# A change to a kernel

A Trainium2 kernel in raw Bass. Each change is traced through the code before it is run; then its result is given, and at the end why.

## The inputs

From the reference program:

~~~python
kernel_name = 'mk_metaformer_d2_conv_nhwc128_r2_41f5a6'
~~~

The reference program's inputs, by name, type and shape:

~~~text
x: float32 [1, 256, 256, 64]
L0_conv_mask: float32 [1, 256, 256]
L0_conv_ln_in_w: float32 [64]
L0_conv_ln_in_b: float32 [64]
L0_conv_w_ap: float32 [64, 64]
L0_conv_b_ap: float32 [64]
L0_conv_w_ag: float32 [64, 64]
L0_conv_b_ag: float32 [64]
L0_conv_w_bp: float32 [64, 64]
L0_conv_b_bp: float32 [64]
L0_conv_w_bg: float32 [64, 64]
L0_conv_b_bg: float32 [64]
L0_conv_ln_out_w: float32 [64]
L0_conv_ln_out_b: float32 [64]
L0_conv_w_z: float32 [64, 64]
L0_conv_b_z: float32 [64]
L0_conv_w_g: float32 [64, 64]
L0_conv_b_g: float32 [64]
L0_ffn_W: float32 [64, 64]
L0_ffn_V: float32 [64, 64]
L0_ffn_gamma: float32 [64]
L0_ffn_beta: float32 [64]
L1_conv_mask: float32 [1, 256, 256]
L1_conv_w_ap: float32 [64, 64]
L1_conv_b_ap: float32 [64]
L1_conv_w_ag: float32 [64, 64]
L1_conv_b_ag: float32 [64]
L1_conv_w_bp: float32 [64, 64]
L1_conv_b_bp: float32 [64]
L1_conv_w_bg: float32 [64, 64]
L1_conv_b_bg: float32 [64]
L1_conv_w_g: float32 [64, 64]
L1_conv_b_g: float32 [64]
L1_conv_w_z: float32 [64, 64]
L1_conv_b_z: float32 [64]
L1_conv_ln_in_w: float32 [64]
L1_conv_ln_in_b: float32 [64]
L1_conv_ln_out_w: float32 [64]
L1_conv_ln_out_b: float32 [64]
L1_ffn_router_w: float32 [64, 8]
L1_ffn_router_b: float32 [8]
L1_ffn_expert_w: float32 [8, 64, 64]
L1_ffn_expert_b: float32 [8, 64]
~~~

## The kernel

This version passes the check below. Parts that the changes do not touch are left out, as marked.

~~~python
from contextlib import ExitStack
import numpy as np
import concourse.bass as bass
from concourse import mybir
F32 = mybir.dt.float32
BF16 = mybir.dt.bfloat16
I32 = mybir.dt.int32
ALU = mybir.AluOpType
ACT = mybir.ActivationFunctionType
AX = mybir.AxisListType
P = 128
N = 256
C = 64
H = 2
R = 4
# ... lines 16 to 20 left out
E = 8
class Scope(ExitStack):
# ... lines 23 to 25 left out
    def sb(self, name, shape, dt=F32):
        return self.enter_context(self.nc.sbuf_tensor(f"{self.tag}_{name}", shape, dt))
    def ps(self, name, shape=(P, 512), dt=F32):
        return self.enter_context(self.nc.psum_tensor(f"{self.tag}_{name}", list(shape), dt))
# ... lines 30 to 39 left out
def constants(nc, ident, ones3, numbers):
    with Scope(nc, "cst") as m:
        made, rows_made = m.sem("made"), m.sem("rows_made")
        with nc.Block() as block:
# ... lines 44 to 50 left out
            def _(pool):
                pool.memset(ident[:], 0.0).then_inc(made, 1)
                pool.memset(numbers[:], -0.5).then_inc(made, 1)
# ... lines 54 to 80 left out
def prepare_weights(nc, tag, weight, bias3, blocks, gain, offset, ident):
    width = len(blocks) * H * C
    with Scope(nc, tag) as m:
# ... lines 84 to 89 left out
        zeroed, loaded, rows, summed, step = (m.sem(n) for n in ("zeroed", "loaded", "rows", "summed", "step"))
        n_loads = len(blocks) * H * 4 + 2 * H
        cuts = [(at, min(at + 512, width)) for at in range(0, width, 512)]
        with nc.Block() as block:
            @block.sync
            def _(sp):
                sp.wait_ge(zeroed, 3)
# ... lines 97 to 113 left out
            def _(dve):
                dve.memset(weight[:], 0.0).then_inc(zeroed, 1)
                dve.memset(bias_rows[:], 0.0).then_inc(zeroed, 1)
                dve.memset(offset_rows[:], 0.0).then_inc(zeroed, 1)
                dve.memset(bias3[:], 0.0).then_inc(step, 1)
                dve.wait_ge(loaded, 16 * n_loads)
                dve.wait_ge(zeroed, 3)
# ... lines 121 to 130 left out
                for q in range(3):
# ... lines 132 to 134 left out
                    if q < 2:
                        dve.tensor_tensor(bias_rows[:], bias_rows[:], part[q][:], ALU.subtract).then_inc(step, 1)
                        at += 1
                        dve.wait_ge(step, at)
                cols = bias3.shape[1]
                for q in range(3):
                    ins = dve.tensor_copy(bias3[32 * q:32 * q + 32, :], part[q][32 * q:32 * q + 32, 0:cols])
                ins.then_inc(step, 1)
        center_weights(nc, tag + "c", [weight[:]], ident, folded)
PLAIN = (1.0, 1e-5)
DOUBLE = (1.0 + 1e-5, 1e-11)
MEASURES = 2
def layer_norm(m, tiles, kind, numbers):
    stats = m.sb("ln_stats", [P, tiles, 6])
    moments = m.sb("ln_moments", [P, tiles, 2])
    var = [m.sb(f"ln_var{q}", [P, tiles]) for q in range(2)]
# ... lines 151 to 159 stand in the diff
            ins = dve.bn_aggr(moments[:, k, :], stats[:, k, :])
        ins.then_inc(counted, 1)
        dve.wait_ge(counted, n * MEASURES + 2)
        dve.tensor_scalar(var[q][:], moments[:, :, 1], *kind, ALU.mult, ALU.add).then_inc(var_made, 1)
# ... lines 164 to 170 stand in the diff
            unit(t * 4 + j, t, j, 3)
    for j in range(4):
        unit(G - 4 + j, G // 4 - 1, j, 3 - j)
def quads_peeled(eng, unit):
    for j in range(4):
        unit(j, 0, j, 3, j > 0)
    with eng.Fori(1, G // 4 - 1) as t:
        for j in range(4):
            unit(t * 4 + j, t, j, 3, True)
    for j in range(4):
        unit(G - 4 + j, G // 4 - 1, j, 3 - j, True)
def conv_project(nc, tag, x, mask, w, a_res, b_dram, gate_dram, ident, ones3, numbers):
    W_COLS = 10 * C
    PER = BLK // R
    PIECE = C // CH // PER
    B_STORED = 16 * H * PER
    with Scope(nc, tag) as m:
        weight = m.sb("weight", [P, W_COLS])
        bias3 = m.sb("bias3", [P, W_COLS], BF16)
        prepare_weights(nc, tag + "p", weight, bias3,
                        [(w["w_ag"], w["b_ag"]), (w["w_bg"], w["b_bg"]), (w["w_ap"], w["b_ap"]),
                         (w["w_bp"], w["b_bp"]), (w["w_g"], w["b_g"])], w["ln_in_w"], w["ln_in_b"],
                        ident)
        mask_sb = m.sb("mask", [P, H, N])
        b_stage = m.sb("b_stage", [P, 2, H, C // CH, BLK, CH])
        xs = [m.sb(f"x{q}", [P, H, R, C]) for q in range(4)]
        xn = [m.sb(f"xn{q}", [P, R, H, C]) for q in range(2)]
        zt = [m.sb(f"zt{q}", [P, R * P]) for q in range(2)]
# ... lines 199 to 205 stand in the diff
        mask_in = m.sem("mask_in")
        x_in = [m.sem(f"x_in{q}") for q in range(4)]
        xn_made, xt_made, zt_made = m.sem("xn_made"), m.sem("xt_made"), m.sem("zt_made")
        v_made, sig_made, prod_made, g_made, gs_made = (
            m.sem(n) for n in ("v_made", "sig_made", "prod_made", "g_made", "gs_made"))
        gs_stored = [m.sem(f"gs_stored{q}") for q in range(2)]
        a_made, b_made = m.sem("a_made"), m.sem("b_made")
        b_stored = [m.sem(f"b_stored{q}") for q in range(2)]
        with nc.Block() as block:
            @block.sync
            def _(sp):
                sp.dma_start(mask_sb[:], mask).then_inc(mask_in, 16)
                sp.sem_inc(xn_made, 4)
                for buf in range(2):
                    sp.sem_inc(b_stored[buf], B_STORED)
                def load(n, j):
                    sp.wait_ge(xn_made, n + 1)
                    sp.dma_start(xs[j][:], x[:, :, bass.ds(n * R, R), :]).then_inc(x_in[j], 16)
# ... lines 224 to 250 left out
            def _(dve):
                dve.sem_inc(prod_made, R)
                dve.sem_inc(a_made, 1)
                dve.sem_inc(b_made, 1)
                def measure(n, t, j):
                    dve.wait_ge(x_in[j], 16 * (t + 1))
                    find_variances(dve, n, j % 2, [xs[j][:, h, i, :] for h in range(H) for i in range(R)])
                def rescale(n, j):
                    dve.wait_ge(known, n + 1)
                    dve.tensor_tensor(xn[j % 2][:].rearrange("p i h c -> p h i c"), xs[j][:],
                                      over(rstd[j % 2][:].rearrange("p (h i) -> p h i", h=H), C),
# ... lines 262 to 266 left out
                measure(0, 0, 0)
                measure(1, 0, 1)
                rescale(0, 0)
                measure(2, 0, 2)
                def unit(u, t, j, ahead):
                    if ahead:
                        rescale(u + 1, (j + 1) % 4)
                    for i in range(R):
# ... lines 275 to 279 left out
                        if i == 1 and ahead > 2:
                            measure(u + 3, t + (j + 3) // 4, (j + 3) % 4)
                quads(dve, unit)
            @block.gpsimd
            def _(pool):
                find_scales(pool, 0, 0)
                find_scales(pool, 1, 1)
                find_scales(pool, 2, 0)
# ... lines 288 to 300 left out
                def unit(u, j, ahead, buf, row):
                    mask_rows(u, 0, buf, row)
                    if ahead > 2:
                        find_scales(pool, u + 3, (j + 3) % 2)
# ... lines 305 to 317 left out
            def _(pe):
# ... lines 319 to 324 left out
                def project(u, q, i):
                    tokens = zt[q][:, i * P:(i + 1) * P]
# ... lines 327 to 333 left out
                    pe.matmul(pv[i][:], tokens, weight[:, 0:8 * C], start=False, stop=True).then_inc(v_made, 1)
                    ins = pe.matmul(pg[q][:, i * 2 * C:(i + 1) * 2 * C], tokens, weight[:, 8 * C:],
# ... lines 336 to 339 left out
                def unit(u, t, j, ahead):
                    for i in range(R):
                        if i == 2 and ahead:
# ... lines 343 to 346 left out
            def _(act):
                act.sem_inc(gs_made, 2)
                act.sem_inc(gs_stored[0], 16)
                act.sem_inc(gs_stored[1], 16)
                def take(n, q):
                    act.wait_ge(xt_made, n + 1)
                    act.activation(zt[q][:], tp[q][:], ACT.Copy).then_inc(zt_made, 1)
                take(0, 0)
                def unit(u, t, j, ahead):
                    q = j % 2
                    for i in range(R):
                        if i == 3 and ahead:
# ... lines 359 to 371 left out
def conv_combine(nc, tag, x, w, a_res, b_dram, gate_dram, out, ident, ones3, numbers):
    TI = P
    TILES = [(h, ih) for h in range(H) for ih in range(N // TI)]
    STEPS = 16
    SR = TI // STEPS
    SC = C // STEPS
    SUBS = SC // CH
    PAIRS = SR // 2
    ROUNDS = len(TILES) + 1
    last_step = len(TILES) * STEPS - 1
    rows = [t.rearrange("p h i c -> p (h i) c") for t in (x, gate_dram, out)]
    with Scope(nc, tag) as m:
        weight = m.sb("weight", [P, H * C])
        bias3 = m.sb("bias3", [P, C], BF16)
        prepare_weights(nc, tag + "p", weight, bias3, [(w["w_z"], w["b_z"])], w["ln_out_w"], w["ln_out_b"], ident)
        ptile = [m.sb(f"p{q}", [P, TI, C]) for q in range(2)]
        bch = [m.sb(f"bch{q}", [P, H, P, CH]) for q in range(SUBS)]
# ... lines 389 to 395 stand in the diff
        b_in = [m.sem(f"b_in{j}") for j in range(SUBS)]
        chunk_used, p_made = m.sem("chunk_used"), m.sem("p_made")
        x_in = [m.sem(f"x_in{q}") for q in range(2)]
        g_in = [m.sem(f"g_in{q}") for q in range(2)]
        pn_made, pt_made, pt_copied, o_made, gated, added, stored = (
            m.sem(n) for n in ("pn_made", "pt_made", "pt_copied", "o_made", "gated", "added", "stored"))
        def rounds(eng, body):
            for r in range(ROUNDS):
                for q in range(2):
                    body(r, 0, q, q == 0, False)
                with eng.Fori(1, STEPS // 2 - 1) as t:
                    for q in range(2):
                        body(r, t, q, False, False)
                for q in range(2):
                    body(r, STEPS // 2 - 1, q, False, q == 1)
# ... lines 411 to 414 left out
        def behind(part, r, t, q, first):
            if r > 0 and not (r == 1 and first):
                half = t + (r - 1) * (STEPS // 2) - (1 - q)
                part(half * 2 + 1 - q, half, 1 - q, r - 2 if first else r - 1)
# ... lines 419 to 426 left out
        def slot(n, tile, i=None):
            at = (n - tile * STEPS) * SR
            return bass.ds(at, SR) if i is None else bass.ds(at + i, 1)
        with nc.Block() as block:
            @block.sync
            def _(sp):
                sp.sem_inc(chunk_used, SUBS)
                def body(r, t, q, first, last):
# ... lines 435 to 443 left out
            def _(pe):
                pe.sem_inc(pt_made, 1)
# ... lines 446 to 464 left out
                def project(n, half, q, tile):
                    pe.wait_ge(pt_copied, n + 1)
                    pe.wait_ge(gated, n + 1)
                    pe.matmul(po[q][:], ones3[:], bias3[:].unsqueeze(1).to_broadcast([P, SR, C]),
                              start=True, stop=True)
                    for j in range(PAIRS):
                        ins = pe.matmul(po[q][:, j * 2 * C:(j + 1) * 2 * C], pt[:, j * P:(j + 1) * P], weight[:],
                                        start=False, stop=True, skip_group_check=True)
                    ins.then_inc(o_made, 1)
                def body(r, t, q, first, last):
                    if r < len(TILES):
                        add_up(r, t * 2 + q, q)
                    behind(project, r, t, q, first)
# ... lines 478 to 481 left out
            def _(dve):
                dve.sem_inc(gated, 2)
                def measure(n, half, q, tile):
                    dve.wait_ge(p_made, (tile + 1) * STEPS + 2)
                    find_variances(dve, n, q, [ptile[tile % 2][:, slot(n, tile, i), :] for i in range(SR)])
                def scale(n, half, q, tile):
                    dve.wait_ge(known, n + 1)
                    dve.wait_ge(pt_made, n + 1)
                    dve.tensor_tensor(pn[:], ptile[tile % 2][:, slot(n, tile), :], over(rstd[q][:], C),
                                      ALU.mult).then_inc(pn_made, 1)
                def gate(n, half, q, tile):
# ... lines 493 to 495 left out
                    dve.tensor_tensor(flat, po[q][:], flat, ALU.mult).then_inc(gated, 1)
                def body(r, t, q, first, last):
                    before(measure, r, t, q, last)
                    now(scale, r, t, q)
                    behind(gate, r, t, q, first)
# ... lines 501 to 503 left out
            def _(pool):
                def rescaling(n, half, q, tile):
                    find_scales(pool, n, q)
                def add(n, half, q, tile):
                    pool.wait_ge(gated, n + 3)
                    pool.wait_ge(x_in[q], (half + 1) * 16)
                    at = ptile[tile % 2][:, slot(n, tile), :]
                    pool.tensor_tensor(at, at, gs[q][:], ALU.add).then_inc(added, 1)
                def body(r, t, q, first, last):
                    before(rescaling, r, t, q, last)
                    behind(add, r, t, q, first)
# ... lines 515 to 517 left out
            def _(act):
                act.sem_inc(p_made, 2)
                def fetch_gate(n, q):
                    act.dma_start(gs[q][:], rows[1][:, bass.ds(n * SR, SR), :]).then_inc(g_in[q], 16)
                fetch_gate(0, 0)
                fetch_gate(1, 1)
                def take_sums(r, s, q):
                    n = s + r * STEPS
                    act.wait_ge(chunk_used, (n + 2) * SUBS)
                    act.activation(ptile[r % 2][:, :, bass.ds(s * SC, SC)].rearrange("p i c -> p c i"),
                                   psum[q][:].rearrange("p (c i) -> p c i", c=SC), ACT.Copy).then_inc(p_made, 1)
                def take_flipped(n, half, q, tile):
                    act.wait_ge(pt_made, n + 2)
                    act.activation(pt[:], tp[q][:], ACT.Copy).then_inc(pt_copied, 1)
                    act.dma_start(ptile[tile % 2][:, slot(n, tile), :],
                                  rows[0][:, bass.ds(n * SR, SR), :]).then_inc(x_in[q], 16)
                def store(n, half, q, tile):
                    act.wait_ge(added, n + 1)
                    act.dma_start(rows[2][:, bass.ds(n * SR, SR), :],
# ... lines 537 to 539 left out
                def body(r, t, q, first, last):
                    if first:
                        behind(store, r, t, q, first)
                        if 2 <= r < len(TILES):
                            act.wait_ge(stored, 16 * STEPS * (r - 1))
                    if r < len(TILES):
                        take_sums(r, t * 2 + q, q)
                    now(take_flipped, r, t, q)
                    if not first:
                        behind(store, r, t, q, first)
                rounds(act, body)
                at_end(store)
                act.wait_ge(stored, 16 * (last_step + 1))
def scan_input(nc, tag, x, w_t, gamma, beta, wx, scale, shift, ident, numbers):
    with Scope(nc, tag) as m:
        weight = m.sb("weight", [P, P])
        average = m.sb("average", [P, P])
        gamma_col, beta_col = m.sb("gamma", [P, 1]), m.sb("beta", [P, 1])
# ... lines 558 to 564 stand in the diff
        inv = m.sb("inv", [P, 1])
        tp = [m.ps(f"tp{q}") for q in range(2)]
        po = [m.ps(f"po{q}") for q in range(2)]
        pm = m.ps("pm")
        pm2 = m.ps("pm2")
        x_in = [m.sem(f"x_in{q}") for q in range(4)]
        w_in, zeroed, w_made = m.sem("w_in"), m.sem("zeroed"), m.sem("w_made")
        xn_made, xt_made, zt_made, o_made, wx_made, counted = (
            m.sem(n) for n in ("xn_made", "xt_made", "zt_made", "o_made", "wx_made", "counted"))
        end = m.sem("end")
        inv_made = m.sem("inv_made")
        averaged = m.sem("averaged")
        with nc.Block() as block:
            @block.sync
            def _(sp):
                sp.wait_ge(zeroed, 1)
# ... lines 581 to 586 left out
            def _(dve):
                dve.memset(weight[:], 0.0).then_inc(zeroed, 1)
        center_weights(nc, tag + "c", [weight[:]], ident, po)
        with nc.Block() as block:
            @block.sync
            def _(sp):
                sp.sem_inc(xn_made, 4)
                with sp.Fori(0, G // 4) as t:
                    for j in range(4):
                        n = t * 4 + j
                        sp.wait_ge(xn_made, n + 1)
                        sp.dma_start(xs[j][:], x[:, :, bass.ds(n * R, R), :]).then_inc(x_in[j], 16)
            @block.vector
            def _(dve):
# ... lines 601 to 611 left out
                def measure(n, t, j):
                    dve.wait_ge(x_in[j], 16 * (t + 1))
                    find_variances(dve, n, j % 2, [xs[j][:, h, i, :] for h in range(H) for i in range(R)])
                def rescale(n, j):
                    dve.wait_ge(known, n + 1)
                    dve.tensor_tensor(xn[j % 2][:].rearrange("p i h c -> p h i c"), xs[j][:],
                                      over(rstd[j % 2][:].rearrange("p (h i) -> p h i", h=H), C),
                                      ALU.mult).then_inc(xn_made, 1)
                def count(u):
                    dve.wait_ge(wx_made, u + 3)
                    dve.bn_stats(batch[:, bass.ds(u, 1), :], wx[:, :, bass.ds(u * R, R)]).then_inc(counted, 1)
                measure(0, 0, 0)
                measure(1, 0, 1)
                rescale(0, 0)
                measure(2, 0, 2)
                def unit(u, t, j, ahead):
                    if ahead:
                        rescale(u + 1, (j + 1) % 4)
                    if ahead > 2:
                        measure(u + 3, t + (j + 3) // 4, (j + 3) % 4)
                    count(u)
                quads(dve, unit)
                dve.wait_ge(counted, G)
# ... lines 635 to 638 left out
                dve.tensor_tensor(diff[:], moments[:, 0:1], means[:], ALU.subtract).then_inc(end, 1)
# ... lines 640 to 651 left out
                dve.tensor_tensor(shift[:], beta_col[:], diff[:], ALU.subtract).then_inc(end, 1)
            @block.gpsimd
            def _(pool):
                find_scales(pool, 0, 0)
                find_scales(pool, 1, 1)
                find_scales(pool, 2, 0)
                def unit(u, t, j, ahead):
                    if ahead > 2:
                        find_scales(pool, u + 3, (j + 3) % 2)
                quads(pool, unit)
                pool.wait_ge(end, 2 * H + 6)
                pool.tensor_tensor(inv[:], inv[:], numbers[:], ALU.pow).then_inc(inv_made, 1)
            @block.tensor
            def _(pe):
# ... lines 666 to 673 left out
                def unit(u, t, j, ahead):
# ... lines 675 to 677 left out
                    pe.matmul(po[q][:], weight[:], zt[q][:], start=True, stop=True).then_inc(o_made, 1)
                    if ahead:
# ... lines 680 to 686 left out
            def _(act):
                act.sem_inc(wx_made, 2)
                def take(n, q):
                    act.wait_ge(xt_made, n + 1)
                    act.activation(zt[q][:], tp[q][:], ACT.Copy).then_inc(zt_made, 1)
                take(0, 0)
                def unit(u, t, j, ahead):
                    q = j % 2
                    act.wait_ge(o_made, u + 1)
                    act.activation(wx[:, :, bass.ds(u * R, R)].rearrange("p s i -> p i s"),
                                   po[q][:].rearrange("p (i s) -> p i s", i=R), ACT.Copy).then_inc(wx_made, 1)
                    if ahead:
                        take(u + 1, 1 - q)
                quads(act, unit)
def scan(nc, tag, v_t, wx, scale, shift, y_dram):
    STEPS = 64
# ... lines 703 to 708 left out
    with Scope(nc, tag) as m:
# ... lines 710 to 720 left out
        v_in, zeroed, started, product, summed, y_made, ends_made, check, counted, again_made = (
            m.sem(n) for n in ("v_in", "zeroed", "started", "product", "summed", "y_made", "ends_made", "check",
                               "counted", "again_made"))
        seen = m.sem("seen")
# ... lines 725 to 738 left out
        def sweeps(eng, run, sets_flag=False):
# ... lines 740 to 742 left out
            with eng.If(flag > 0):
                with eng.Fori(1, CHUNKS) as k:
                    eng.wait_ge(again_made, k)
                    eng.sem_inc(seen, 1)
# ... lines 747 to 749 left out
                    if sets_flag:
                        with eng.If(more < 1):
                            eng.sem_inc(again_made, 1)
        with nc.Block() as block:
            @block.tensor
            def _(pe):
                pe.wait_ge(v_in, 16 * H)
                pe.wait_ge(zeroed, 4)
# ... lines 758 to 769 left out
                def run(sweep):
# ... lines 771 to 773 left out
                    pe.matmul(pc[0:1, 0:1], worst[:], ones_col[:], start=True, stop=True).then_inc(counted, 1)
                sweeps(pe, run)
            @block.vector
            def _(dve):
                dve.memset(vt[:], 0.0).then_inc(zeroed, 1)
                dve.memset(start[:], 0.0).then_inc(zeroed, 1)
                dve.memset(found[:], 0.0).then_inc(zeroed, 1)
                dve.memset(ones_col[:], 1.0).then_inc(zeroed, 1)
# ... lines 782 to 797 left out
                dve.wait_ge(zeroed, 4)
# ... lines 799 to 803 left out
                def run(sweep):
# ... lines 805 to 812 left out
                    dve.tensor_tensor(ends[:], found[:], start[:], ALU.subtract).then_inc(check, 1)
# ... lines 814 to 820 left out
                    dve.wait_ge(counted, sweep + 1)
# ... lines 822 to 824 left out
            def _(act):
                act.sem_inc(stored[0], 16 * SH)
                act.sem_inc(stored[1], 16 * SH)
# ... lines 828 to 843 left out
            def _(sp):
                sp.wait_ge(zeroed, 1)
# ... lines 846 to 855 left out
                def run(sweep):
# ... lines 857 to 859 left out
                    sp.sem_inc(seen, 1)
                sweeps(sp, run)
def add_scan(nc, tag, x, y_dram, out, ident):
    GB = BLK // R
    with Scope(nc, tag) as m:
        yb = [m.sb(f"y{q}", [P, P, BLK]) for q in range(2)]
        xs = [m.sb(f"x{q}", [P, H, R, C]) for q in range(4)]
        tp = [m.ps(f"tp{q}") for q in range(2)]
        y_in = [m.sem(f"y_in{q}") for q in range(2)]
        x_in = [m.sem(f"x_in{q}") for q in range(4)]
        stored = [m.sem(f"stored{q}") for q in range(4)]
        flipped, added, y_used = m.sem("flipped"), m.sem("added"), m.sem("y_used")
        with nc.Block() as block:
            @block.sync
            def _(sp):
                with sp.Fori(0, G // 4) as t:
                    for j in range(4):
                        sp.wait_ge(stored[j], (t + 1) * 16)
                        sp.dma_start(xs[j][:], x[:, :, bass.ds((t * 4 + j) * R, R), :]).then_inc(x_in[j], 16)
            @block.gpsimd
            def _(pool):
                pool.sem_inc(y_used, 2)
# ... lines 882 to 887 left out
            def _(pe):
                with pe.Fori(0, NB // 2) as b2:
                    for buf in range(2):
                        pe.wait_ge(y_in[buf], (b2 + 1) * 16)
                        for g in range(GB):
# ... lines 893 to 897 left out
                            if g == GB - 1:
                                pe.wait_ge(flipped, n + 1)
                                pe.sem_inc(y_used, 1)
            @block.vector
            def _(dve):
                dve.sem_inc(added, 2)
                with dve.Fori(0, G // 4) as t:
                    for j in range(4):
                        n = t * 4 + j
                        dve.wait_ge(x_in[j], (t + 1) * 16)
                        dve.wait_ge(flipped, n + 1)
                        at = xs[j][:].rearrange("p h i c -> p i h c")
# ... lines 910 to 912 left out
            def _(act):
                for j in range(4):
                    act.sem_inc(stored[j], 16)
                with act.Fori(0, G // 4) as t:
                    for j in range(4):
                        n = t * 4 + j
                        act.wait_ge(added, n + 3)
                        act.dma_start(out[:, :, bass.ds(n * R, R), :], xs[j][:]).then_inc(stored[j], 16)
                for j in range(4):
                    act.wait_ge(stored[j], 16 * (G // 4 + 1))
def experts(nc, tag, x, router_w, router_b, expert_w, expert_b, out, ident, ones3, numbers):
    T = H * R
    FAR = 1e30
    F16 = mybir.dt.float16
    with Scope(nc, tag) as m:
        router = m.sb("router", [P, H * E])
        router3 = m.sb("router3", [P, E], BF16)
        router_rows = m.sb("router_rows", [P, E])
        part = m.sb("part", [P, 3, E], BF16)
        expert = m.sb("expert", [P, E, P])
        expert_bias = m.sb("expert_bias", [T * E, R, P])
        spread = m.sb("spread", [P, R, E, P], F16)
        twice = m.sb("twice", [P, T * E])
        rank = m.sb("rank", [P, E])
        xs = [m.sb(f"x{q}", [P, H, R, C]) for q in range(4)]
        xn = m.sb("xn", [P, R, H, C])
# ... lines 939 to 945 stand in the diff
        work = m.sb("work", [P, T, E])
        top = m.sb("top", [P, 2, T])
        pick = m.sb("pick", [P, T])
# ... lines 949 to 955 stand in the diff
        tp = m.ps("tp")
        tb = m.ps("tb")
        pr = m.ps("routing")
        pl, pw = pr[:, 0:T * E], pr[:, P:2 * P]
        pb = [m.ps(f"spread{q}") for q in range(2)]
        po = [m.ps(f"po{q}") for q in range(2)]
        zeroed, loaded, made = (m.sem(n) for n in ("zeroed", "loaded", "made"))
        n_loads = H + 3 + H * E + T
# ... lines 964 to 970 stand in the diff
                    sp.dma_start(router_rows[32 * q:32 * q + 1, :], router_b.unsqueeze(0)).then_inc(loaded, 16)
                for h in range(H):
                    for e in range(E):
                        sp.dma_start(expert[h * C:(h + 1) * C, e, h * C:(h + 1) * C], expert_w[e]).then_inc(loaded, 16)
                    for i in range(R):
                        at = (i * H + h) * E
# ... lines 977 to 983 stand in the diff
                ins.then_inc(zeroed, 1)
                dve.tensor_tensor(twice[:], ident[:, 0:C], ident[:, C:2 * C], ALU.add).then_inc(made, 1)
                dve.wait_ge(made, 1)
                by_tile = twice[:].rearrange("p (i h e) -> p i e h", h=H, e=E)
                for i in range(R):
                    ins = dve.tensor_copy(spread[:, i].rearrange("p e (h c) -> p e h c", h=H), over(by_tile[:, i], C))
                ins.then_inc(made, 1)
                dve.wait_ge(loaded, 16 * n_loads)
                at = 2
                for q in range(3):
                    dve.tensor_copy(part[:, q, :], router_rows[:]).then_inc(made, 1)
                    at += 1
                    dve.wait_ge(made, at)
                    if q < 2:
                        dve.tensor_tensor(router_rows[:], router_rows[:], part[:, q, :], ALU.subtract).then_inc(made, 1)
                        at += 1
                        dve.wait_ge(made, at)
                for q in range(3):
                    ins = dve.tensor_copy(router3[32 * q:32 * q + 32, :], part[32 * q:32 * q + 32, q, :])
                ins.then_inc(made, 1)
        center_weights(nc, tag + "c", [router[:], expert[:].rearrange("p a c -> p (a c)")], ident, po)
        x_in = [m.sem(f"x_in{q}") for q in range(4)]
        xn_made, xt_made, xt_copied, l_made, y_copied, y_turned = (
            m.sem(n) for n in ("xn_made", "xt_made", "xt_copied", "l_made", "y_copied", "y_turned"))
        gap_made, share_made, w_made, w_turned, w_copied, w_split, spread_made, xe_made, o_made, out_made, route = (
            m.sem(n) for n in ("gap_made", "share_made", "w_made", "w_turned", "w_copied", "w_split", "spread_made",
# ... lines 1010 to 1013 left out
        with nc.Block() as block:
            @block.sync
            def _(sp):
                sp.sem_inc(out_made, 4)
                with sp.Fori(0, G // 4) as t:
                    for j in range(4):
                        n = t * 4 + j
                        sp.wait_ge(out_made, n + 1)
                        sp.dma_start(xs[j][:], x[:, :, bass.ds(n * R, R), :]).then_inc(x_in[j], 16)
            @block.vector
            def _(dve):
                def measure(n, t, j):
                    dve.wait_ge(x_in[j], 16 * (t + 1))
                    find_variances(dve, n, j % 2, [xs[j][:, h, i, :] for h in range(H) for i in range(R)])
                def choose(n, part):
# ... lines 1029 to 1033 left out
                    def rank_them():
                        return dve.tensor_tensor(work[:], work[:], rank[:].unsqueeze(1).to_broadcast([P, T, E]),
# ... lines 1036 to 1048 left out
                    if part == 2:
                        after(5)
                        dve.tensor_tensor(first[:], work[:], over(pick[:], E), ALU.is_ge).then_inc(route, 1)
                        after(6)
                        dve.scalar_tensor_tensor(logit[:], first[:], -FAR, logit[:], ALU.mult, ALU.add
# ... lines 1054 to 1056 left out
                    if part == 3:
                        after(8)
                        dve.tensor_tensor(gap[:], top[:, 1, :], top[:, 0, :], ALU.subtract).then_inc(gap_made, 1)
                        candidates(top[:, 1, :]).then_inc(route, 1)
                        after(9)
                        rank_them().then_inc(route, 1)
                    if part == 4:
                        after(10)
                        dve.tensor_reduce(pick[:], work[:], AX.X, ALU.max).then_inc(route, 1)
                        after(11)
                        dve.tensor_tensor(second[:], work[:], over(pick[:], E), ALU.is_ge).then_inc(route, 1)
                    if part == 5:
                        after(12)
                        dve.wait_ge(share_made, n + 1)
                        dve.tensor_tensor(first[:], first[:], over(share[:, 0, :], E), ALU.mult).then_inc(route, 1)
                        dve.tensor_tensor(second[:], second[:], over(share[:, 1, :], E), ALU.mult).then_inc(route, 1)
                        after(14)
# ... lines 1074 to 1087 stand in the diff
                    dve.tensor_tensor(xe[e % 2][:], pb[e % 2][:], xt[j][:], ALU.mult).then_inc(xe_made, 1)
                def finish(n, t, j):
                    dve.wait_ge(y_turned, n + 2)
                    dve.wait_ge(stored[j], (t + 1) * 16)
                    dve.tensor_tensor(outs[j][:].rearrange("p h i c -> p i h c"),
                                      tb[:].rearrange("p (i h c) -> p i h c", i=R, h=H),
                                      xs[j][:].rearrange("p h i c -> p i h c"), ALU.add).then_inc(out_made, 1)
                dve.sem_inc(xe_made, 2)
                measure(0, 0, 0)
# ... lines 1097 to 1115 stand in the diff
            def _(pool):
                def rescale(n, j):
                    find_scales(pool, n, j % 2)
                    pool.wait_ge(known, n + 1)
                    pool.wait_ge(xt_made, n + 1)
# ... lines 1121 to 1131 stand in the diff
                for j in range(4):
                    act.sem_inc(stored[j], 16)
                def take(n, j):
                    act.wait_ge(xt_made, n + 2)
                    act.activation(xt[j][:], tp[:], ACT.Copy).then_inc(xt_copied, 1)
                def take_outputs(n, j):
                    act.wait_ge(o_made, n + 1)
                    act.wait_ge(y_turned, n + 1)
                    act.activation(yt[:], po[j % 2][:], ACT.Copy).then_inc(y_copied, 1)
                def weigh(n):
# ... lines 1142 to 1147 stand in the diff
                act.sem_inc(y_copied, 2)
# ... lines 1149 to 1154 stand in the diff
                    if ahead > 1:
                        take(u + 2, (j + 2) % 4)
                    if ahead:
# ... lines 1158 to 1163 stand in the diff
                for j in range(4):
                    act.wait_ge(stored[j], 16 * (G // 4 + 1))
            @block.tensor
            def _(pe):
                pe.sem_inc(xt_made, 1)
                pe.sem_inc(xe_used, 2)
                def flip(n):
                    pe.wait_ge(xn_made, n + 1)
                    pe.wait_ge(xt_copied, n + 1)
                    for i in range(R):
                        ins = pe.transpose(tp[:, i * P:(i + 1) * P], xn[:, i].rearrange("p h c -> p (h c)"), ident[:])
                    ins.then_inc(xt_made, 1)
                def rate(n, j):
                    pe.matmul(pl, ones3[:], router3[:].unsqueeze(1).to_broadcast([P, T, E]), start=True, stop=True)
                    pe.wait_ge(xt_copied, n + 2)
                    for i in range(R):
                        ins = pe.matmul(pl[:, i * H * E:(i + 1) * H * E], xt[j][:, i * P:(i + 1) * P], router[:],
                                        start=False, stop=True, skip_group_check=True)
                    ins.then_inc(l_made, 1)
                def turn_shares(n):
                    pe.wait_ge(w_made, n + 1)
# ... lines 1185 to 1191 stand in the diff
                                        start=True, stop=True)
# ... lines 1193 to 1199 stand in the diff
                    if e == 0:
                        pe.wait_ge(y_copied, u + 1)
                    pe.matmul(po[q][:], expert[:, e, :], xe[e % 2][:], start=e == 0, stop=True,
                              skip_group_check=e > 0).then_inc(xe_used, 1)
                    if e == E - 1:
                        pe.wait_ge(xe_used, (u + 1) * E + 2)
                        pe.sem_inc(o_made, 1)
                def turn_outputs(n):
                    pe.wait_ge(y_copied, n + 3)
                    pe.wait_ge(out_made, n + 4)
                    for i in range(R):
# ... lines 1211 to 1216 stand in the diff
                flip(1)
                turn_shares(0)
                spread_out(0, 0, 0)
                rate(1, 1)
                def unit(u, t, j, ahead, behind):
                    q = j % 2
                    for e in range(E):
                        if e + 1 < E:
                            spread_out(u, q, e + 1)
                        elif ahead:
                            spread_out(u + 1, 1 - q, 0)
                        if e == 1 and behind:
                            turn_outputs(u - 1)
                        if e == 2 and ahead > 1:
# ... lines 1231 to 1237 stand in the diff
                            add_bias(q)
                quads_peeled(pe, unit)
                turn_outputs(G - 1)
CONV = ["ln_in_w", "ln_in_b", "w_ap", "b_ap", "w_ag", "b_ag", "w_bp", "b_bp", "w_bg", "b_bg", "ln_out_w",
        "ln_out_b", "w_z", "b_z", "w_g", "b_g"]
def build(nc, a, out):
    def scratch(name, shape):
        return nc.dram_tensor(name, shape, F32, kind="Internal").ap()
    b_dram = scratch("b_scratch", [H, C // CH, P, H, RB, BLK, CH])
    gate_dram = scratch("gate_scratch", [P, H, N, C])
    t0 = scratch("after_conv0", [P, H, N, C])
    y_dram = scratch("scan_scratch", [P, NB, P, BLK])
    t1 = scratch("after_scan", [P, H, N, C])
    t2 = scratch("after_conv1", [P, H, N, C])
    with ExitStack() as s:
        ident = s.enter_context(nc.sbuf_tensor("ident", [P, P], F32))
        ones3 = s.enter_context(nc.sbuf_tensor("ones3", [P, P], BF16))
        numbers = s.enter_context(nc.sbuf_tensor("numbers", [P, 1], F32))
        constants(nc, ident, ones3, numbers)
        for layer, (x, y) in enumerate([(a["x"], t0), (t1, t2)]):
            w = {k: a[f"L{layer}_conv_{k}"] for k in CONV}
            with nc.sbuf_tensor(f"a_res{layer}", [P, H, C, N], F32) as a_res:
                conv_project(nc, f"cp{layer}", x, a[f"L{layer}_conv_mask"], w, a_res, b_dram, gate_dram, ident,
                             ones3, numbers)
                conv_combine(nc, f"cc{layer}", x, w, a_res, b_dram, gate_dram, y, ident, ones3, numbers)
            if layer == 0:
                with nc.sbuf_tensor("wx", [P, P, N], F32) as wx, nc.sbuf_tensor("bn_scale", [P, 1], F32) as scale, \
                        nc.sbuf_tensor("bn_shift", [P, 1], F32) as shift:
                    scan_input(nc, "si", t0, a["L0_ffn_W_t"], a["L0_ffn_gamma"], a["L0_ffn_beta"], wx, scale, shift,
                               ident, numbers)
                    scan(nc, "sc", a["L0_ffn_V_t"], wx, scale, shift, y_dram)
                add_scan(nc, "as", t0, y_dram, t1, ident)
        experts(nc, "ex", t2, a["L1_ffn_router_w"], a["L1_ffn_router_b"], a["L1_ffn_expert_w"],
                a["L1_ffn_expert_b"], out, ident, ones3, numbers)
def kernel(**inputs):
# ... lines 1273 to 1275 left out
    for name, value in inputs.items():
# ... lines 1277 to 1281 left out
        elif name in ("L0_ffn_W", "L0_ffn_V"):
            name, v = name + "_t", v.T
# ... lines 1284 to 1291 left out
~~~

## The check

Each version is built for the chip and then run in the instruction-level simulator with its race detector on. The run must end, and the outputs must be finite and agree with the reference within bounds. A version can fail by a data race, a semaphore race, a deadlock, NaN or inf, wrong values, a read of memory that it has not written, or a refusal by the build. The simulator fills memory that was never written with NaN and refuses most reads of bytes that still belong to an earlier tile.

## Change 1, to the kernel above

~~~diff
--- before.py
+++ after.py
@@ -151,9 +151,14 @@
     rstd = [m.sb(f"ln_rstd{q}", [P, tiles]) for q in range(2)]
     counted, var_made, known, seen = (m.sem(n) for n in ("ln_counted", "ln_var_made", "ln_known", "ln_seen"))
     def find_variances(dve, n, q, tokens):
+        take_stats(dve, tokens, 0)
+        finish_variances(dve, n, q)
+    def take_stats(dve, tokens, first):
         for k, tile in enumerate(tokens):
-            ins = dve.bn_stats(stats[:, k, :], tile)
-        ins.then_inc(counted, 1)
+            ins = dve.bn_stats(stats[:, first + k, :], tile)
+        if first + len(tokens) == tiles:
+            ins.then_inc(counted, 1)
+    def finish_variances(dve, n, q):
         dve.wait_ge(counted, n * MEASURES + 1)
         dve.sem_inc(seen, 1)
         for k in range(tiles):
@@ -164,7 +169,7 @@
     def find_scales(pool, n, q):
         pool.wait_ge(var_made, n + 1)
         pool.tensor_tensor(rstd[q][:], var[q][:], numbers[:, 0:1].to_broadcast([P, tiles]), ALU.pow).then_inc(known, 1)
-    return find_variances, find_scales, rstd, known
+    return find_variances, find_scales, rstd, known, (take_stats, finish_variances)
 def quads(eng, unit):
     with eng.Fori(0, G // 4 - 1) as t:
         for j in range(4):
@@ -199,7 +204,7 @@
         sig = m.sb("sig", [P, R, 4 * C])
         prod = m.sb("prod", [P, R, 2, H, C])
         gs = [m.sb(f"gs{q}", [P, H, R, C]) for q in range(2)]
-        find_variances, find_scales, rstd, known = layer_norm(m, H * R, DOUBLE, numbers)
+        find_variances, find_scales, rstd, known, _ = layer_norm(m, H * R, DOUBLE, numbers)
         tp = [m.ps(f"tp{q}") for q in range(2)]
         pg = [m.ps(f"pg{q}") for q in range(2)]
         pv = [m.ps(f"pv{i}") for i in range(R)]
@@ -389,7 +394,7 @@
         gs = [m.sb(f"g{q}", [P, SR, C]) for q in range(2)]
         pn = m.sb("pn", [P, SR, C])
         pt = m.sb("pt", [P, PAIRS * P])
-        find_variances, find_scales, rstd, known = layer_norm(m, SR, PLAIN, numbers)
+        find_variances, find_scales, rstd, known, _ = layer_norm(m, SR, PLAIN, numbers)
         psum = [m.ps(f"sum{q}") for q in range(2)]
         tp = [m.ps(f"tp{q}") for q in range(2)]
         po = [m.ps(f"po{q}") for q in range(2)]
@@ -558,7 +563,7 @@
         xs = [m.sb(f"x{q}", [P, H, R, C]) for q in range(4)]
         xn = [m.sb(f"xn{q}", [P, R, H, C]) for q in range(2)]
         zt = [m.sb(f"zt{q}", [P, R * P]) for q in range(2)]
-        find_variances, find_scales, rstd, known = layer_norm(m, H * R, PLAIN, numbers)
+        find_variances, find_scales, rstd, known, _ = layer_norm(m, H * R, PLAIN, numbers)
         batch = m.sb("batch", [P, G, 6])
         moments = m.sb("moments", [P, 2])
         means, diff, var = m.sb("means", [P, 1]), m.sb("diff", [P, 1]), m.sb("var", [P, 1])
@@ -939,7 +944,7 @@
         xt = [m.sb(f"xt{q}", [P, R * P]) for q in range(4)]
         xe = [m.sb(f"xe{q}", [P, R * P]) for q in range(2)]
         yt = m.sb("yt", [P, R * P])
-        find_variances, find_scales, rstd, known = layer_norm(m, T, PLAIN, numbers)
+        find_variances, find_scales, rstd, known, (take_stats, finish_variances) = layer_norm(m, T, PLAIN, numbers)
         logit = m.sb("logit", [P, T, E])
         first = m.sb("first", [P, T, E])
         second = m.sb("second", [P, T, E])
@@ -949,7 +954,7 @@
         gap = m.sb("gap", [P, T])
         share = m.sb("share", [P, 2, T])
         shares = m.sb("shares", [P, 2, T * E])
-        wt = [m.sb(f"wt{q}", [T * E, P]) for q in range(2)]
+        wt = [m.sb(f"wt{q}", [P, P]) for q in range(2)]
         wt16 = [m.sb(f"wt16{q}", [P, P], F16) for q in range(2)]
         whole16 = m.sb("whole16", [P, P], F16)
         outs = [m.sb(f"out{q}", [P, H, R, C]) for q in range(4)]
@@ -964,7 +969,7 @@
         with nc.Block() as block:
             @block.sync
             def _(sp):
-                sp.wait_ge(zeroed, 6)
+                sp.wait_ge(zeroed, 7)
                 for h in range(H):
                     sp.dma_start(router[h * C:(h + 1) * C, h * E:(h + 1) * E], router_w).then_inc(loaded, 16)
                 for q in range(3):
@@ -977,7 +982,7 @@
                         sp.dma_start(expert_bias[at:at + E, i, h * C:(h + 1) * C], expert_b).then_inc(loaded, 16)
             @block.vector
             def _(dve):
-                for t in (router, router_rows, expert, expert_bias, router3):
+                for t in (whole16, router, router_rows, expert, expert_bias, router3):
                     dve.memset(t[:], 0.0).then_inc(zeroed, 1)
                 for e in range(E):
                     ins = dve.memset(rank[:, e:e + 1], float(E - e))
@@ -1074,14 +1079,6 @@
                         dve.tensor_tensor(shares[:], twofold(first), twofold(second), ALU.add).then_inc(w_made, 1)
                 def twofold(t):
                     return t[:].rearrange("p t e -> p (t e)").unsqueeze(1).to_broadcast([P, 2, T * E])
-                def split(n, q):
-                    dve.wait_ge(w_turned, n + 1)
-                    dve.tensor_copy(wt[q][:], pw[0:T * E, :])
-                    dve.tensor_copy(whole16[:], pw).then_inc(w_split, 1)
-                    dve.wait_ge(w_split, n * 2 + 1)
-                    dve.tensor_copy(wt16[q][0:C, :], whole16[0:C, :])
-                    dve.tensor_tensor(wt16[q][C:P, :], pw[C:P, :], whole16[C:P, :], ALU.subtract
-                                      ).then_inc(w_split, 1)
                 def scale_inputs(u, j, e):
                     dve.wait_ge(spread_made, u * E + e + 1)
                     dve.wait_ge(xe_used, u * E + e + 1)
@@ -1097,19 +1094,24 @@
                 measure(1, 0, 1)
                 for part in range(6):
                     choose(0, part)
-                split(0, 0)
                 measure(2, 0, 2)
                 def unit(u, t, j, ahead, behind):
                     for e in range(E):
                         scale_inputs(u, j, e)
-                        if e == 3 and behind:
+                        if e == 2 and behind:
                             finish(u - 1, t - 1 if j == 0 else t, (j + 3) % 4)
-                        if e < 6 and ahead:
+                        if e < 5 and ahead:
                             choose(u + 1, e)
-                        if e == 6 and ahead:
-                            split(u + 1, (j + 1) % 2)
-                        if e == 7 and ahead > 2:
-                            measure(u + 3, t + (j + 3) // 4, (j + 3) % 4)
+                        if e == 4 and ahead:
+                            choose(u + 1, 5)
+                        if ahead > 2:
+                            j3 = (j + 3) % 4
+                            if e == 5:
+                                dve.wait_ge(x_in[j3], 16 * (t + (j + 3) // 4 + 1))
+                            if e in (5, 6):
+                                take_stats(dve, [xs[j3][:, e - 5, i, :] for i in range(R)], (e - 5) * R)
+                            if e == 7:
+                                finish_variances(dve, u + 3, j3 % 2)
                 quads_peeled(dve, unit)
                 finish(G - 1, G // 4 - 1, 3)
             @block.gpsimd
@@ -1121,11 +1123,17 @@
                     pool.tensor_tensor(xn[:].rearrange("p i h c -> p h i c"), xs[j][:],
                                        over(rstd[j % 2][:].rearrange("p (h i) -> p h i", h=H), C),
                                        ALU.mult).then_inc(xn_made, 1)
+                def split_shares(n, q):
+                    pool.wait_ge(w_copied, n + 1)
+                    pool.tensor_tensor(wt16[q][:], wt[q][:], whole16[:], ALU.subtract).then_inc(w_split, 1)
                 rescale(0, 0)
                 rescale(1, 1)
+                split_shares(0, 0)
                 def unit(u, t, j, ahead):
                     if ahead > 1:
                         rescale(u + 2, (j + 2) % 4)
+                    if ahead:
+                        split_shares(u + 1, (j + 1) % 2)
                 quads(pool, unit)
             @block.scalar
             def _(act):
@@ -1142,6 +1150,11 @@
                     act.wait_ge(gap_made, n + 1)
                     act.activation(share[:, 0, :], gap[:], ACT.Sigmoid, scale=-1.0)
                     act.activation(share[:, 1, :], gap[:], ACT.Sigmoid).then_inc(share_made, 1)
+                def take_shares(n, q):
+                    act.wait_ge(w_turned, n + 1)
+                    act.wait_ge(w_split, n + 1)
+                    act.activation(wt[q][:], pw, ACT.Copy)
+                    act.activation(whole16[C:P, :], pw[C:P, :], ACT.Copy).then_inc(w_copied, 1)
                 def store(n, j):
                     act.wait_ge(out_made, n + 5)
                     act.dma_start(out[:, :, bass.ds(n * R, R), :], outs[j][:]).then_inc(stored[j], 16)
@@ -1149,6 +1162,7 @@
                 take(0, 0)
                 take(1, 1)
                 weigh(0)
+                take_shares(0, 0)
                 def unit(u, t, j, ahead, behind):
                     if behind:
                         take_outputs(u - 1, (j + 3) % 4)
@@ -1158,6 +1172,8 @@
                         weigh(u + 1)
                     if behind:
                         store(u - 1, (j + 3) % 4)
+                    if ahead:
+                        take_shares(u + 1, (j + 1) % 2)
                 quads_peeled(act, unit)
                 take_outputs(G - 1, 3)
                 store(G - 1, 3)
@@ -1185,7 +1201,7 @@
                     pe.transpose(pw, shares[:].rearrange("p b t -> p (b t)"), ident[:]).then_inc(w_turned, 1)
                 def spread_out(u, q, e):
                     if e == 0:
-                        pe.wait_ge(w_split, u * 2 + 2)
+                        pe.wait_ge(w_split, u + 2)
                     pe.wait_ge(xe_made, u * E + e + 1)
                     for i in range(R):
                         ins = pe.matmul(pb[e % 2][:, i * P:(i + 1) * P], spread[:, i, e, :], wt16[q][:],
@@ -1193,7 +1209,7 @@
                     ins.then_inc(spread_made, 1)
                 def add_bias(q):
                     for i in range(R):
-                        pe.matmul(po[q][:, i * P:(i + 1) * P], expert_bias[:, i, :], wt[q][:], start=False, stop=True,
+                        pe.matmul(po[q][:, i * P:(i + 1) * P], expert_bias[:, i, :], wt[q][0:T * E, :], start=False, stop=True,
                                   skip_group_check=True)
                 def add_expert(u, q, e):
                     pe.wait_ge(xe_made, u * E + e + 3)
@@ -1211,6 +1227,7 @@
                         ins = pe.transpose(tb[:, i * P:(i + 1) * P], yt[:, i * P:(i + 1) * P], ident[:])
                     ins.then_inc(y_turned, 1)
                 pe.sem_inc(xt_copied, 1)
+                pe.sem_inc(w_split, 1)
                 pe.sem_inc(y_turned, 1)
                 flip(0)
                 rate(0, 0)
@@ -1231,7 +1248,7 @@
                             flip(u + 2)
                         if e == 4 and ahead > 1:
                             rate(u + 2, (j + 2) % 4)
-                        if e == 6 and ahead:
+                        if e == 5 and ahead:
                             turn_shares(u + 1)
                         add_expert(u, q, e)
                         if e == 0:
~~~

### Trace

1. The diff, hunk by hunk.
- layer_norm: find_variances splits into take_stats (stats, counted) and finish_variances; both are returned.
- Three callers take a fifth value `_`; experts takes both helpers.
- wt grows from [64,128] to [128,128] fp32.
- SP waits `zeroed` 7; whole16 joins the memsets.
- DVE `split` is removed, with its waits on w_turned and w_split.
- DVE unit: finish at e==2, choose(5) at e==4, stats at e==5,6, finish_variances at e==7.
- Pool gains split_shares (wt, whole16 into wt16; w_copied, w_split).
- ACT gains take_shares (pw into wt, whole16; w_turned, w_split, w_copied).
- PE: waits w_split u+2, reads wt[q][0:64], adds `sem_inc(w_split, 1)`, turn_shares moves to e==5.

2. layer_norm. With first=0 and len==tiles the old callers behave as before. In experts tiles=8: e==5 writes stats 0..3 with no increment, e==6 writes 4..7, 4+4==8, counted +1. The order h*R+i is kept. counted reaches 2n+1, then 2n+2. The x_in wait value equals that of measure(u+3). Closed.

3. zeroed: six memsets plus rank give 7, matching the wait. whole16[0:64] is zero from an earlier block and never rewritten. Growth of wt is nil per partition (512 B either way). w_copied is already among the printed semaphore names.

4. Values. wt16[0:64] = f16(pw − 0); wt16[64:128] = f16(pw − f16(pw)). The old split gave the same. wt[0:64] = pw[0:64] as before. Pool operands are all SBUF and start at partition 0; ACT reads PSUM, writes SBUF. Both are legal by memory. On an fp32/fp16 mix for Pool the Trainium skill says only that the ordinary elementwise path computes in fp32.

5. w_split counts. PE's seed gives 1; split_shares(n) makes n+2. take_shares(0) waits 1 (seed), take_shares(1) waits 2 (split 0 done, so whole16 is free). spread_out(u,·,0) waits u+2 = split u. Each split needs w_copied, which needs the previous value, so each wait has one meeting increment. For the last n=G−1 the value G+1 is reached. No cycle: turn_shares(u+1) at PE e==5 needs w_made from DVE e==4, which needs spread_made 8u+5, issued at PE e==3.

6. Reuse of wt[q] and wt16[q]. take_shares(n) overwrites wt[q], last read by add_bias in PE unit n−2. It waits w_turned n+1, from a transpose in unit n−1, later in PE's stream; the Trainium skill, "TensorE: Matmul & The Clock Gate", states matmuls start and end in program order. wt16[q] follows through w_copied. Both closed by w_turned.

7. The bank of `pr`. `pl, pw = pr[:, 0:T * E], pr[:, P:2 * P]`: columns 0..63 and 128..255 of one 2 KiB bank, all 128 partitions. Users: PE writes pl (rate) and pw (turn_shares), DVE reads pl (choose, lines left out), and now ACT reads pw. Before, both readers were DVE. The Trainium skill, "PSUM — Partial Sum Buffer", states that any two engines on one bank and quadrant collide, at disjoint columns and read against read too. Each pair needs an order.

8. Prologue. PE: `turn_shares(0)`, `spread_out(0, 0, 0)` (waits w_split 2), `rate(1, 1)`. w_split 2 follows w_copied 1, so rate(1) comes after ACT's read. Ordered.

9. Steady PE against ACT. Unit 0: rate(2) at e==4, turn_shares(1) at e==5, ACT's take_shares(1) after w_turned 2. PE's next touch of the bank is rate(3) at unit 1 e==4, after spread_out(1,·,0) at unit 0 e==7 waited w_split 3. Ordered through Pool. turn_shares(n+1) overwriting pw is covered the same way.

10. DVE reads of pl against ACT reads of pw. DVE reads logits n+1 in choose(n+1, 0) at unit n, e==0 (the read line is left out). In unit u, e==0, `scale_inputs(u, j, 0)` waits spread_made 8u+1, the matmuls issued after w_split u+2, hence after take_shares(u) completed. choose(u+1, 0) follows it. take_shares(u+1) waits w_turned u+2, after w_made, which follows the route chain of choose(u+1). For u=0: scale_inputs(0,0,0) needs spread_made 1, after w_split 2. Ordered on both sides.

11. DVE reads of pl against PE writes. rate(u+2) at PE unit u e==4 follows add_expert(u,q,3), which waits xe_made 8u+6, that is scale_inputs(u,·,3) complete. DVE's parts 0, 1, 2 of choose(u+1) precede it with `after` waits between them. This is unchanged. turn_shares(u+1) waits w_made u+2, after all of choose(u+1). choose(u+2,0) follows w_split u+3, after that transpose. Is rate's first matmul at e==4 separated from ACT? Step 9 closes it. start=True in rate clears bits over the bank but not data, and pw is written by a transpose that overwrites.

12. `shares` and first/second. choose(u+2,5) rewrites shares in DVE unit u+1; turn_shares(u+1) read it. The removed split waited w_turned; now scale_inputs(u+1,·,0) gives the order via spread_made after w_split u+3. Closed. choose(4) then choose(5) are now neighbours; part 5 opens with `after(12)`, covering `second`.

13. finish at e==2. It waits y_turned n+2 with n=u−1; turn_outputs(u−1) sits at PE e==1 and waits y_copied u+2 from ACT take_outputs(u−1), first in ACT unit u, which needs o_made u. ACT reaches it after take_shares(u) of unit u−1, which needs only w_turned u+1. No cycle. ACT unit u: take(u+2) needs flip at PE e==2, weigh(u+1) needs gap_made at DVE e==3, store(u−1) needs finish at e==2; take_shares follows. All are reachable.

14. Pool order. Unit u: rescale(u+2) waits var_made u+3, from finish_variances(u+2) at DVE unit u−1 e==7, then split_shares(u+1). DVE e==7 needs spread_made 8(u−1)+8, issued at PE e==6 of unit u−1, independent of split u+1. split(u) ran in Pool unit u−1, after rescale(u+1). No cycle. Prologue: rescale(1) needs xt_made 2 from flip(0); split 0 follows.

15. stats reuse. take_stats(u+3) overwrites stats read by bn_aggr of u+2, which ended in counted 2n+2, waited by DVE. var[q] and rstd keep their old timing: finish_variances stays at e==7. moments unchanged. The two ACT copies write disjoint tiles; only the second increments w_copied, and the PSUM page calls the ScalarE queue strict FIFO. The removed split relied on the same single trailing increment for wt.

16. Weighing. No count mismatch, cycle, unwritten read or value change was found. The riskiest new access is ACT's read of pw in the bank shared with pl; it is closed by `pe.wait_ge(w_split, u + 2)` in spread_out, with spread_made carrying the order to DVE. The remaining risks are the left-out pl read and the mixed-dtype Pool subtract. The forecast is a pass.

Verdict before the run: it passes the check (chance of passing: 77 in 100).

### Result

The version passed the check.

## Why change 1 passed

A near version failed with a data race:

~~~text
RaceCondition: Serialization hazard (Pool instruction with Q7 core 0 reading SBUF partitions 64-79 then Pool instruction with Q7 core 4 reading SBUF partitions 64-79): the earlier instruction is Pool instruction #1239 and engine Pool is only synchronized with Pool instructions through #1238 when the current instruction issues; two Q7 cores both reading, or both writing, the same 16 SBUF partitions at the same time can corrupt data and hang the Pool engine (seen on trn2 hardware). Make the Pool engine wait for the earlier instruction's completion before it issues the current one.
Earlier instruction:
[cut]
~~~

From that version to this one:

~~~diff
--- before.py
+++ after.py
@@ -970,5 +970,5 @@
             @block.sync
             def _(sp):
-                sp.wait_ge(zeroed, 6)
+                sp.wait_ge(zeroed, 7)
                 for h in range(H):
                     sp.dma_start(router[h * C:(h + 1) * C, h * E:(h + 1) * E], router_w).then_inc(loaded, 16)
@@ -983,5 +983,5 @@
             @block.vector
             def _(dve):
-                for t in (router, router_rows, expert, expert_bias, router3):
+                for t in (whole16, router, router_rows, expert, expert_bias, router3):
                     dve.memset(t[:], 0.0).then_inc(zeroed, 1)
                 for e in range(E):
@@ -1124,16 +1124,15 @@
                                        over(rstd[j % 2][:].rearrange("p (h i) -> p h i", h=H), C),
                                        ALU.mult).then_inc(xn_made, 1)
-                def split_rest(n, q):
+                def split_shares(n, q):
                     pool.wait_ge(w_copied, n + 1)
-                    pool.tensor_tensor(wt16[q][C:P, :], wt[q][C:P, :], whole16[C:P, :], ALU.subtract
-                                       ).then_inc(w_split, 1)
+                    pool.tensor_tensor(wt16[q][:], wt[q][:], whole16[:], ALU.subtract).then_inc(w_split, 1)
                 rescale(0, 0)
                 rescale(1, 1)
-                split_rest(0, 0)
+                split_shares(0, 0)
                 def unit(u, t, j, ahead):
                     if ahead > 1:
                         rescale(u + 2, (j + 2) % 4)
                     if ahead:
-                        split_rest(u + 1, (j + 1) % 2)
+                        split_shares(u + 1, (j + 1) % 2)
                 quads(pool, unit)
             @block.scalar
@@ -1156,6 +1155,5 @@
                     act.wait_ge(w_split, n + 1)
                     act.activation(wt[q][:], pw, ACT.Copy)
-                    act.activation(whole16[C:P, :], pw[C:P, :], ACT.Copy)
-                    act.activation(wt16[q][0:C, :], pw[0:C, :], ACT.Copy).then_inc(w_copied, 1)
+                    act.activation(whole16[C:P, :], pw[C:P, :], ACT.Copy).then_inc(w_copied, 1)
                 def store(n, j):
                     act.wait_ge(out_made, n + 5)
~~~

The most fragile place is the new Pool instruction `split_shares`. In the near version it ran on partitions 64 to 127: `pool.tensor_tensor(wt16[q][C:P, :], wt[q][C:P, :], whole16[C:P, :], ALU.subtract`. By the message's rule, Q7 cores are counted from the operand's start partition, so core 0 reads partitions 64-79. A full-width Pool instruction reads those partitions with core 4. The likely pair is `split_rest` followed by `find_scales` of the next `rescale`. That instruction waits only `var_made`, so Pool does not wait for the split to finish before it.

The passing version uses `pool.tensor_tensor(wt16[q][:], wt[q][:], whole16[:], ALU.subtract)`. It starts at partition 0, like the Pool instructions of `rescale`, so each core keeps its own 16 partitions and no wait is needed. Values hold because `whole16` joins the memsets and ACT rewrites only `whole16[C:P, :]`. Rows 0 to 63 therefore subtract zero, which replaces the near version's ACT copy into `wt16[q][0:C, :]`. Six memsets plus `rank` give 7, matching `sp.wait_ge(zeroed, 7)`.

ACT's read of `pw` shares a bank with `pl`. It is ordered by `pe.wait_ge(w_split, u + 2)` and carried to DVE by `spread_made`. The chip was not run.

The trace in hindsight. Step 13 is false in one clause: it says `take_shares(u)` needs only `w_turned` u+1, but it also waits `act.wait_ge(w_split, n + 1)`. That count comes from split u−1, which is already done, so the step's finding of no cycle stands. Steps 5 and 8 to 10 closed the counts and the shared bank. Step 4 noted that the Pool operands "start at partition 0", the fact that separates this version from the near one, but used it only for legality. Step 14 followed Pool's order only for cycles, and no step examined Pool neighbours for this hazard: `split_shares` followed by `find_scales` with no wait on `w_split`. Steps 10 and 11 rested on the left-out read of `pl`, and step 7 assumed it. The result settles both open doubts of step 16 for the build and the simulator: the fp32/fp16 Pool subtract is accepted, and the `pl` read is ordered.

To carry over. When a change adds a Pool compute instruction, compare its start partition with that of the neighbouring Pool instructions. If they differ and both instructions read, or both write, the same partitions, different Q7 cores serve those partitions, and Pool must wait for the earlier instruction's completion.
